# A change to a kernel

A Trainium2 kernel in Tile. Each change is traced through the code before it is run; then its result is given, and at the end why.

## The inputs

From the reference program:

~~~python
kernel_name = 'mk_hybrid_d1_jaxref_r4_fc7ed8'
~~~

The reference program's inputs, by name, type and shape:

~~~text
L0_attn_a_query: float32 [2, 1024, 512]
L0_attn_a_Wq: float32 [512, 512]
L0_attn_a_Wk: float32 [512, 512]
L0_attn_a_Wv: float32 [512, 512]
L0_attn_a_Wout: float32 [512, 512]
L0_attn_a_lambda_q1: float32 [16]
L0_attn_a_lambda_k1: float32 [16]
L0_attn_a_lambda_q2: float32 [16]
L0_attn_a_lambda_k2: float32 [16]
L0_attn_a_rms_weight: float32 [32]
L0_attn_b_ln_w: float32 [512]
L0_attn_b_ln_b: float32 [512]
L0_attn_b_W_in: float32 [512, 1536]
L0_attn_b_b_in: float32 [1536]
L0_attn_b_W_out: float32 [512, 512]
L0_attn_b_b_out: float32 [512]
L0_ffn_router_w: float32 [8, 512]
L0_ffn_down_w: float32 [8, 16, 512]
L0_ffn_up_w: float32 [8, 512, 16]
~~~

## The kernel

This version passes the check below. Parts that the changes do not touch are left out, as marked.

~~~python
import math
from contextlib import ExitStack
import numpy as np
import concourse.bass as bass
import concourse.tile as tile
from concourse import mybir
from concourse.masks import make_identity
from concourse._compat import with_exitstack
F32 = mybir.dt.float32
AF = mybir.ActivationFunctionType
ALU = mybir.AluOpType
AX = mybir.AxisListType
PSUM = bass.MemoryType.PSUM
P = 128
NB, T, E = 2, 1024, 512
NT = NB * T
JT = T // P
NTILE = NT // P
EC = E // P
NH, HD = 16, 16
NQ = 4
NE, NI = 8, 16
LAMBDA_INIT = 0.8 - 0.6 * math.exp(-0.3 * 12)
EPS = 1e-5
NEG = -1e30
def constants():
    f = np.float32
    t = np.arange(T, dtype=f)
    def tiled(a):
        return np.ascontiguousarray(a.reshape(JT, P, -1).transpose(1, 0, 2).reshape(P, -1))
    inv = (f(1.0) / np.power(f(10000.0), np.arange(0, HD, 2, dtype=f) / f(HD))).astype(f)
    fr = np.outer(t, inv).astype(f)
    rope_a = np.concatenate([tiled(np.cos(fr)), tiled(np.sin(fr)), tiled(-np.sin(fr))], axis=1).astype(f)
    rot = E // 2
    inv = (f(1.0) / np.power(f(10000.0), np.arange(0, rot, 2, dtype=f) / f(rot))).astype(f)
    fr = (t[:, None] * inv[None, :]).astype(f)
    rope_b = np.concatenate([tiled(np.cos(fr)), tiled(np.sin(fr))], axis=1).astype(f)
    x = np.linspace(0.0, 1.0, T // 2 + 1)
    taps = np.fft.irfft(np.exp(-0.5 * (x / 0.15) ** 2), n=T)
    lag = (128 * np.arange(JT)[None, :, None] + np.arange(P)[None, None, :] - np.arange(P)[:, None, None]) % T
    filt_k = taps[lag].reshape(P, JT * P).astype(f)
    tri = np.tile(np.tril(np.ones((NE, NE), f), -1).reshape(1, -1), (P, 1))
    return {"c_rope_a": rope_a, "c_rope_b": rope_b, "c_filt": filt_k, "c_tri": tri}
@with_exitstack
def hybrid_layer_kernel(ctx: ExitStack, tc: tile.TileContext, i: dict, out: bass.AP):
# ... lines 46 to 48 left out
    const = ctx.enter_context(tc.tile_pool(name="const", bufs=1))
    stat = ctx.enter_context(tc.tile_pool(name="stat", bufs=4))
    x_dram = i["query"].rearrange("b (j p) e -> p (b j) e", p=P)
    out_v = out.rearrange("b (j p) e -> p (b j) e", p=P)
    ident = const.tile([P, P], F32, tag="ident", name="ident")
    make_identity(nc, ident)
    def rsqrt(v, n, key):
        r0 = stat.tile([P, n], F32, tag=f"r0_{n}", name=f"r0_{key}")
        nc.scalar.activation(r0, v, AF.Ln)
        nc.scalar.activation(r0, r0, AF.Exp, scale=-0.5)
        t = stat.tile([P, n], F32, tag=f"rt_{n}", name=f"rt_{key}")
        nc.vector.scalar_tensor_tensor(t, v, -0.5, r0, ALU.mult, ALU.mult)
        nc.vector.tensor_mul(t, t, r0)
        r = stat.tile([P, n], F32, tag=f"rr_{n}", name=f"rr_{key}")
        nc.vector.scalar_tensor_tensor(r, t, 1.5, r0, ALU.add, ALU.mult)
        return r
    def norm_stats(srcs, key):
        n = len(srcs)
        mv = stat.tile([P, n, 2], F32, tag=f"mv_{n}", name=f"mv_{key}")
        for k, s in enumerate(srcs):
            st = stat.tile([P, 6], F32, tag="bnst", name=f"bn_{key}_{k}")
            nc.vector.bn_stats(st, s)
            nc.vector.bn_aggr(mv[:, k, :], st)
        v = stat.tile([P, n], F32, tag=f"var_{n}", name=f"var_{key}")
        nc.vector.tensor_scalar_add(v, mv[:, :, 1], EPS)
        return mv, rsqrt(v, n, key)
    def normalize(dst, src, mv, rstd, k):
        nc.vector.tensor_scalar(
            dst, src, mv[:, k, 0:1], rstd[:, k : k + 1], ALU.subtract, ALU.mult
        )
    PLACE = [4, 5, 6, 7, 3, 2, 1, 0]
    late = ctx.enter_context(ExitStack())
    with ExitStack() as sa:
        keep = sa.enter_context(tc.tile_pool(name="keep", bufs=1))
        a_sb = [keep.tile([P, JT, E], F32, tag=f"a{b}", name=f"a_{b}") for b in range(NB)]
        wrms = keep.tile([P, 1], F32, tag="wrms", name="wrms")
        neg_lam = keep.tile([P, 1], F32, tag="neg_lam", name="neg_lam")
        with ExitStack() as sp:
            early = ExitStack()
            wa = early.enter_context(tc.tile_pool(name="wa", bufs=1, side="right"))
            proj = early.enter_context(tc.tile_pool(name="proj", bufs=2, side="right"))
            big = sp.enter_context(tc.tile_pool(name="big", bufs=1))
            tally = sp.enter_context(tc.tile_pool(name="tally", bufs=2))
            work = sp.enter_context(tc.tile_pool(name="work", bufs=2))
            ps_s = sp.enter_context(tc.tile_pool(name="ps_s", bufs=3, space=PSUM))
            ps_m = sp.enter_context(tc.tile_pool(name="ps_m", bufs=2, space=PSUM))
            def misc(name):
                return ps_m.tile([P, 512], F32, tag="misc", name=name)
            def spare(name):
                return ps_s.tile([P, 2, 512], F32, tag="s", name=name)[:, 0, :]
            xin = {}
            def load_x(n):
                xin[n] = proj.tile([P, E], F32, tag="xin", name=f"xin_{n}", bufs=4)
                nc.sync.dma_start(xin[n], x_dram[:, n, :])
            for n in range(4):
                load_x(n)
            rope_a = wa.tile([P, 3, JT, HD // 2], F32, tag="rope_a", name="rope_a_sb")
            nc.sync.dma_start(rope_a, i["c_rope_a"].rearrange("p (s j f) -> p s j f", s=3, j=JT))
            wqkv = wa.tile([P, EC, NQ, 384], F32, tag="wqkv", name="wqkv")
            for qt in range(NQ):
                for w, name in enumerate(("Wq", "Wk", "Wv")):
                    nc.sync.dma_start(
                        wqkv[:, :, qt, w * P : (w + 1) * P],
                        i[name][:, qt * P : (qt + 1) * P].rearrange("(c p) f -> p c f", p=P),
                    )
                if qt == 0:
                    for n in range(4, JT):
                        load_x(n)
            for k in range(4):
                nc.sync.dma_start(wrms[32 * k : 32 * k + 32, :], i["rms_weight"].rearrange("(p o) -> p o", o=1))
            lam_in = wa.tile([P, 4, HD], F32, tag="lam_in", name="lam_in")
            for k, name in enumerate(("lambda_q1", "lambda_q2", "lambda_k1", "lambda_k2")):
                nc.sync.dma_start(lam_in[:, k, :], i[name].partition_broadcast(P))
            wdr = const.tile([P, EC, P + NE], F32, tag="wdr", name="wdr_sb")
            nc.sync.dma_start(wdr, i["w_dr"].rearrange("(c p) f -> p c f", p=P))
            wup = const.tile([P, E], F32, tag="wup", name="wup_sb")
            nc.sync.dma_start(wup, i["w_up"])
            tri = const.tile([P, NE, NE], F32, tag="tri", name="tri_sb")
            nc.sync.dma_start(tri, i["c_tri"].rearrange("p (e f) -> p e f", e=NE))
            mask = big.tile([P, T], F32, tag="mask", name="mask")
            nc.gpsimd.memset(mask, 0.0)
            nc.gpsimd.affine_select(
                out=mask[:, T - P : T],
                in_=mask[:, T - P : T],
# ... lines 133 to 139 left out
            for k in range(2):
                qp = wa.tile([P, 16, 32], F32, tag=f"qkpad{k}", name=f"qkpad{k}")
                nc.gpsimd.memset(qp, 0.0)
                qkpads.append(qp)
            vals = [big.tile([P, JT, P], F32, tag=f"v{k}", name=f"v{k}") for k in range(3)]
            lp = wa.tile([P, 2, HD], F32, tag="lp", name="lp")
            nc.vector.tensor_mul(lp, lam_in[:, 0:2, :], lam_in[:, 2:4, :])
            ls = wa.tile([P, 2], F32, tag="ls", name="ls")
# ... lines 148 to 154 left out
            def norm(b, g):
                xs = [xin[b * JT + 2 * g + k] for k in range(2)]
                mv, rstd = norm_stats(xs, f"a{b}_{g}")
                for k in range(2):
                    normalize(xs[k], xs[k], mv, rstd, k)
            def spread(b, j, bank):
                if j == 0:
                    xnT[b] = wa.tile([P, EC, T], F32, tag="xnT", name=f"xnT_{b}")
                xt = xin[b * JT + j]
                tp = bank(f"xnTp_{b}_{j}")
                for c in range(EC):
                    nc.tensor.transpose(tp[:, c * P : (c + 1) * P], xt[:, c * P : (c + 1) * P], ident)
                nc.scalar.copy(xnT[b][:, :, j * P : (j + 1) * P], tp.rearrange("p (c q) -> p c q", c=EC))
            qkT = {}
            COS, SIN, NSIN = range(3)
            def project(b, qt, j, bank, lo=0, hi=384):
                pp = bank(f"qkv_{b}_{qt}_{j}_{lo}")
                for c in range(EC):
                    nc.tensor.matmul(
                        pp[:, lo:hi],
                        xnT[b][:, c, j * P : (j + 1) * P],
                        wqkv[:, c, qt, lo:hi],
                        start=(c == 0),
                        stop=(c == EC - 1),
                    )
                if hi == 384:
                    nc.scalar.copy(vals[(b * NQ + qt) % 3][:, j, :], pp[:, 256:384])
                if lo == 256:
                    return
                key = f"{b}_{qt}_{j}"
                raw = proj.tile([P, 16, HD // 2, 2], F32, tag="raw", name=f"raw_{key}")
                nc.scalar.copy(raw, pp[:, 0:256].rearrange("p (g f s) -> p g f s", g=16, s=2))
                cos = rope_a[:, COS, j, None, :, None].to_broadcast([P, 16, HD // 2, 2])
                sin = rope_a[:, SIN, j, None, :].to_broadcast([P, 16, HD // 2])
                nsin = rope_a[:, NSIN, j, None, :].to_broadcast([P, 16, HD // 2])
                rb = proj.tile([P, 16, HD // 2, 2], F32, tag="rb", name=f"rb_{key}")
                nc.gpsimd.tensor_mul(rb[:, :, :, 0], raw[:, :, :, 1], nsin)
                nc.gpsimd.tensor_mul(rb[:, :, :, 1], raw[:, :, :, 0], sin)
                nc.gpsimd.tensor_mul(raw, raw, cos)
                nc.gpsimd.tensor_add(
                    qkpads[j % 2][:, :, 0:HD],
                    raw.rearrange("p g f s -> p g (f s)"),
                    rb.rearrange("p g f s -> p g (f s)"),
                )
            def turn(b, qt, j, bank):
                if j == 0:
                    qkT[b, qt] = big.tile([P, 2, 2, T], F32, tag="qkT", name=f"qkT_{b}_{qt}", bufs=2)
                tp = bank(f"qkTp_{b}_{qt}_{j}")
                qp = qkpads[j % 2]
                for c in range(4):
                    nc.tensor.transpose(
                        tp[:, c * P : (c + 1) * P],
                        qp[:, 4 * c : 4 * c + 4, :].rearrange("p g f -> p (g f)"),
                        ident,
                    )
                nc.scalar.copy(
                    qkT[b, qt][:, :, :, j * P : (j + 1) * P], tp.rearrange("p (s k q) -> p s k q", s=2, k=2)
                )
            PHASES = []
            for h in range(2):
                for e in range(4):
                    PHASES.append([(h, 7 - e, 5 * h + e, 0)] + ([(h, e - 1, 5 * h + e, 1)] if e else []))
            PHASES.insert(4, [(0, 3, 4, 1), (1, 3, 9, 1)])
            NP = len(PHASES)
            units = [(b, qt, blk) for b in range(NB) for qt in range(NQ) for blk in range(2)]
            NU = len(units)
            least, sums = {}, {}
            weights, turned = {}, {}
            held = {}
            def scores(n, ph):
                b, qt, blk = units[n]
                t = qkT[b, qt]
                rows = PHASES[ph]
                if ph == 0:
                    least[n] = tally.tile([P, 10, 2, 2], F32, tag="least", name=f"least_{n}")
                    sums[n] = [
                        tally.tile([P, 10, 2], F32, tag=f"sums{mm}", name=f"sums{mm}_{n}")
                        for mm in range(2)
                    ]
                    nc.gpsimd.memset(sums[n][0], 1.0)
                key = f"{n}_{ph}"
                s = [ps_s.tile([P, T], F32, tag="s", name=f"s{mm}_{key}") for mm in range(2)]
                ps = [
                    work.tile([P, T], F32, tag=f"p{mm}", name=f"p{mm}_{key}", bufs=(4, 2)[mm])
                    for mm in range(2)
                ]
                pieces, spans, at = [], [], 0
                for h, j, e, side in rows:
                    w = P * (j + 1)
                    spans.append((at, w, e, side))
                    for s0 in range(0, w, 512):
                        pieces.append((h, j, at + s0, s0, min(512, w - s0)))
                    at += w
                assert at == T
                for h, j, c0, s0, w in pieces:
                    for mm in range(2):
                        r0 = 64 * h + 32 * mm
                        nc.tensor.matmul(
                            s[mm][:, c0 : c0 + w],
                            t[r0 : r0 + HD, 0, blk, j * P : (j + 1) * P],
                            t[r0 : r0 + HD, 1, blk, s0 : s0 + w],
                            start=True,
                            stop=True,
                        )
                held[n, ph] = s, ps, spans
            def exponentials(n, ph):
                s, ps, spans = held[n, ph]
                for mm in range(2):
                    for c0, w, e, side in spans:
                        low = least[n][:, e, side, mm : mm + 1]
                        sv = s[mm][:, c0 : c0 + w]
                        nc.vector.tensor_tensor_reduce(
                            sv, sv, mask[:, T - w : T], -(HD**-0.5), 3.0e38, ALU.add, ALU.min, low
                        )
                    for c0, w, e, side in spans:
                        low = least[n][:, e, side, mm : mm + 1]
                        sv = s[mm][:, c0 : c0 + w]
                        nc.scalar.activation(
                            ps[mm][:, c0 : c0 + w],
                            sv,
                            AF.Exp,
                            bias=low,
                            scale=-1.0,
                            accum_out=sums[n][mm][:, e, side : side + 1],
                        )
            def join(n, ph):
                _, ps, spans = held.pop((n, ph))
                key = f"{n}_{ph}"
                (e0, i0), (e1, i1) = spans[0][2:], spans[-1][2:]
                if len(spans) == 1:
                    pick = (slice(None), slice(e0, e0 + 1), i0)
                elif e0 == e1:
                    pick = (slice(None), e0, slice(0, 2))
                else:
                    pick = (slice(None), slice(e0, e1 + 1, e1 - e0), 1)
                ratio = tally.tile([P, 2], F32, tag="ratio", name=f"ratio_{key}", bufs=4)
                rv = ratio[:, 0 : len(spans)]
                nc.vector.reciprocal(rv, sums[n][1][pick])
                nc.vector.scalar_tensor_tensor(rv, sums[n][0][pick], neg_lam, rv, ALU.mult, ALU.mult)
                for k, (c0, w, e, side) in enumerate(spans):
                    nc.vector.scalar_tensor_tensor(
                        ps[0][:, c0 : c0 + w],
                        ps[1][:, c0 : c0 + w],
                        ratio[:, k : k + 1],
                        ps[0][:, c0 : c0 + w],
                        ALU.mult,
                        ALU.add,
                    )
                weights[n, ph] = ps[0]
            def transpose(n, ph, half):
                if half == 0:
                    dt = work.tile([P, JT, P], F32, tag="dt", name=f"dt_{n}_{ph}", bufs=7)
                    k = 0
                    for h, j, _, _ in PHASES[ph]:
                        for kk in range(j + 1):
                            turned[n, h, j, kk] = (dt, k)
                            k += 1
                    weights[n, ph] = (weights[n, ph], dt)
                d, dt = weights[n, ph]
                tp = misc(f"dtp_{n}_{ph}_{half}")
                for k in range(4):
                    c0 = 512 * half + k * P
                    nc.tensor.transpose(tp[:, k * P : (k + 1) * P], d[:, c0 : c0 + P], ident)
                nc.scalar.copy(dt[:, 4 * half : 4 * half + 4, :], tp.rearrange("p (k q) -> p k q", k=4))
            def weigh(n, h):
                b, qt, blk = units[n]
                po = misc(f"po_{n}_{h}")
                col = 32 * (2 * blk + h)
                order = [[(7 - g, k) for k in range(8 - g)] + [(g, k) for k in range(g + 1)] for g in range(4)]
                for step in range(JT + 1):
                    for g in range(4):
                        j, k = order[g][step]
                        dt, at = turned[n, h, j, k]
                        c0 = 0 if j >= 4 else P
                        nc.tensor.matmul(
                            po[32 * g : 32 * g + 32, c0 : c0 + P],
                            vals[(b * NQ + qt) % 3][:, k, col : col + 32],
                            dt[:, at, :],
                            start=(k == 0),
                            stop=(k == j),
                            tile_position=(0, 32 * g),
                        )
                oT = work.tile([P, 2 * P], F32, tag="oT", name=f"oT_{n}_{h}")
                nc.scalar.copy(oT, po[:, 0 : 2 * P])
                turned[n, h] = oT
            def finish(n, h):
                key = f"{n}_{h}"
                oT = turned[n, h]
                tp = misc(f"oTp_{key}")
                for k in range(2):
                    nc.tensor.transpose(tp[:, k * P : (k + 1) * P], oT[:, k * P : (k + 1) * P], ident)
                turned[n, h] = tp
            def place(n, h):
                b, qt, blk = units[n]
                key = f"{n}_{h}"
                tp = turned[n, h]
                rec = tally.tile([P, 5, 2], F32, tag="rec", name=f"rec_{key}")
                nc.vector.reciprocal(rec, sums[n][0][:, 5 * h : 5 * h + 5, :])
                col = 32 * (4 * qt + 2 * blk + h)
                for side in range(2):
                    nc.vector.tensor_mul(
                        a_sb[b][:, 4 * side : 4 * side + 4, col : col + 32],
                        tp[:, side * P : (side + 1) * P].rearrange("p (g f) -> p g f", g=4),
                        rec[:, side : side + 4, side, None].to_broadcast([P, 4, 32]),
                    )
            small, large = {}, {}
            def at(which, t, what, *args):
                which.setdefault(t, []).append((what, args))
            def do(which, t):
                for what, args in which.pop(t, ()):
                    what(*args)
            for n in range(NU):
                t = n * NP
                nxt = n // 2 + 1
                if nxt < NB * NQ:
                    b, qt = divmod(nxt, NQ)
                    for k, (t_in, t_turn, t_v) in enumerate(((0, 3, 3), (1, 4, 4), (4, 6, 6), (5, 8, 8))):
                        j = 4 * (n % 2) + k
                        if qt == 0:
                            if j % 2 == 0:
                                for q in range(2):
                                    at(large, t + t_in - 12 + q, load_x, b * JT + j + q)
                                at(large, t + t_in - 4, norm, b, j // 2)
                            at(small, t + t_in - 1, spread, b, j, misc)
                        at(large, t + t_in, project, b, qt, j, misc, 0, 256)
                        at(large, t + t_v, project, b, qt, j, misc, 256, 384)
                        at(small, t + t_turn, turn, b, qt, j, misc)
                for h, (t_sum, t_end) in enumerate(((7, 8), (NP + 2, NP + 3))):
                    at(large, t + t_sum, weigh, n, h)
                    at(small, t + t_end, finish, n, h)
                    at(large, t + t_end, place, n, h)
            ordered = {mybir.EngineType.PE, mybir.EngineType.DVE, mybir.EngineType.Activation}
            with tc.manual_schedule(engines=ordered):
                for j in range(JT):
                    if j % 2 == 0:
                        norm(0, j // 2)
                    spread(0, j, spare)
                for j in range(JT + 1):
                    if j < JT:
                        project(0, 0, j, spare)
                    if j >= 1:
                        turn(0, 0, j - 1, spare)
                for t in range(NU * NP + 4):
                    now, last, old = (divmod(t - k, NP) if 0 <= t - k < NU * NP else None for k in range(3))
                    if now:
                        scores(*now)
# ... lines 401 to 409 left out
                    if t == (NU - 2) * NP:
                        early.close()
                        xpool = late.enter_context(
                            tc.tile_pool(name="xpool", bufs=1, side="right", reuse_waits="tile")
                        )
                        x_sb = xpool.tile([P, NTILE, E], F32, tag="x", name="x_sb")
                        for g in range(4):
                            nc.sync.dma_start(x_sb[:, 4 * g : 4 * g + 4, :], x_dram[:, 4 * g : 4 * g + 4, :])
                        mixw = sa.enter_context(
                            tc.tile_pool(name="mixw", bufs=1, side="right", reuse_waits="tile")
                        )
                        filt = mixw.tile([P, JT, P], F32, tag="filt", name="filt_sb")
                        nc.sync.dma_start(filt, i["c_filt"].rearrange("p (d q) -> p d q", d=JT))
                        wout = mixw.tile([P, EC, E], F32, tag="wout", name="wout_sb")
                        nc.sync.dma_start(wout, i["Wout"].rearrange("(c p) f -> p c f", p=P))
                        for c in range(EC):
                            nc.gpsimd.tensor_scalar_mul(wout[:, c, :], wout[:, c, :], wrms)
                assert not small and not large
        with ExitStack() as sb:
            wb = sb.enter_context(tc.tile_pool(name="wb", bufs=1, reuse_waits="tile"))
            work = sb.enter_context(tc.tile_pool(name="workb", bufs=2, reuse_waits="tile"))
            ps_w = sb.enter_context(tc.tile_pool(name="ps_w", bufs=6, space=PSUM))
            ps_t = sb.enter_context(tc.tile_pool(name="ps_t", bufs=2, space=PSUM))
            def load_b(name, src, shape):
                t = wb.tile(shape, F32, tag=name, name=f"{name}_sb")
                nc.sync.dma_start(t, src)
                return t
            win = wb.tile([P, EC, 3 * E], F32, tag="win", name="win_sb")
            for c in range(EC):
                nc.sync.dma_start(win[:, c, :], i["W_in"][c * P : (c + 1) * P, :])
            lnw = load_b("lnw", i["ln_w"].rearrange("(c p) -> p c", p=P), [P, EC])
            lnb = load_b("lnb", i["ln_b"].rearrange("(c p) -> p c", p=P), [P, EC])
            rope_b = load_b(
                "rope_b", i["c_rope_b"].rearrange("p (s j f) -> p s j f", s=2, j=JT), [P, 2, JT, E // 4]
            )
            wob = load_b("wob", i["W_out"].rearrange("(c p) f -> p c f", p=P), [P, EC, E])
            bias = wb.tile([P, 3 * E], F32, tag="bias", name="bias_sb")
            nc.sync.dma_start(bias, i["b_in"].partition_broadcast(P))
            bout = wb.tile([P, E], F32, tag="bout", name="bout_sb")
            nc.sync.dma_start(bout, i["b_out"].partition_broadcast(P))
            one = wb.tile([P, 1], F32, tag="one", name="one")
            nc.gpsimd.memset(one, 1.0)
            def wide(name):
                return ps_w.tile([P, 512], F32, tag="wide", name=name)
            def w2k(name, tag, bufs=2):
                return work.tile([P, E], F32, tag=tag, name=name, bufs=bufs)
            def transposed(dst, src, key):
                tp = ps_t.tile([P, 512], F32, tag="tp", name=f"tp_{key}")
                for c in range(EC):
                    nc.tensor.transpose(tp[:, c * P : (c + 1) * P], src[:, c * P : (c + 1) * P], ident)
                nc.scalar.copy(dst, tp.rearrange("p (c q) -> p c q", c=EC))
            def moments(n, key):
                st = stat.tile([P, 6], F32, tag="bnst", name=f"bn_{key}")
                nc.vector.bn_stats(st, x_sb[:, n, :])
                mv = stat.tile([P, 2], F32, tag="mv", name=f"mv_{key}")
                nc.vector.bn_aggr(mv, st)
                return mv
            ys, yns, yTs = {}, {}, {}
            def filtered(n):
                b, j = divmod(n, JT)
                y = wide(f"y_{n}")
                for k in range(JT):
                    nc.tensor.matmul(
                        y, filt[:, (j - k) % JT, :], a_sb[b][:, PLACE[k], :], start=(k == 0), stop=(k == JT - 1)
                    )
                sq = w2k(f"sq_{n}", "sq", bufs=1)
                nc.scalar.activation(sq, y, AF.Square)
                ms = stat.tile([P, NH], F32, tag="ms", name=f"ms_{n}")
# ... lines 478 to 481 left out
                nc.vector.tensor_mul(
                    yns[n].rearrange("p (h f) -> p h f", h=NH),
                    y.rearrange("p (h f) -> p h f", h=NH),
                    r[:, :, None].to_broadcast([P, NH, 2 * HD]),
                )
            def mixed(n):
                yT = work.tile([P, EC, P], F32, tag="yT", name=f"yT_{n}", bufs=1)
                transposed(yT, yns[n], f"y{n}")
                yTs[n] = yT
            def projected(n):
                z = wide(f"z_{n}")
                for c in range(EC):
                    nc.tensor.matmul(z, yTs[n][:, c, :], wout[:, c, :], start=(c == 0), stop=(c == EC - 1))
                nc.vector.tensor_add(x_sb[:, n, :], x_sb[:, n, :], z)
            scales, xns, xTs, hidden, acts = {}, {}, {}, {}, {}
            def expert_norm(ns, which):
                key = f"f{which}_{ns[0]}"
                g = len(ns)
                mv = stat.tile([P, g, 2], F32, tag=f"mv_{g}", name=f"mv_{key}")
                for k, n in enumerate(ns):
                    st = stat.tile([P, 6], F32, tag="bnst", name=f"bn_{key}_{k}")
                    nc.vector.bn_stats(st, x_sb[:, n, :])
                    nc.vector.bn_aggr(mv[:, k, :], st)
                v = stat.tile([P, g], F32, tag=f"var_{g}", name=f"var_{key}")
                nc.vector.tensor_scalar_add(v, mv[:, :, 1], EPS)
                r = rsqrt(v, g, key)
                if g == 1:
                    xns[n] = w2k(f"xn_{key}", "xn")
                    nc.vector.tensor_scalar(xns[n], x_sb[:, n, :], mv[:, 0, 0:1], r, ALU.subtract, ALU.mult)
                    return
                shift = stat.tile([P, g], F32, tag=f"shift_{g}", name=f"shift_{key}")
                nc.vector.scalar_tensor_tensor(shift, mv[:, :, 0], -1.0, r, ALU.mult, ALU.mult)
                for k, n in enumerate(ns):
                    scales[n] = r[:, k : k + 1], shift[:, k : k + 1]
            def expert_turn(ns, which):
                for n in ns:
                    if n in scales:
                        r, shift = scales.pop(n)
                        xns[n] = w2k(f"xn_g{n}", "xn")
                        nc.scalar.activation(xns[n], x_sb[:, n, :], AF.Identity, bias=shift, scale=r)
                    key = f"f{which}_{n}"
                    xTs[n] = work.tile([P, EC, P], F32, tag="fxT", name=f"xT_{key}", bufs=4)
                    transposed(xTs[n], xns.pop(n), key)
            def expert_hidden(ns, which):
                key = f"f{which}_{ns[0]}"
                hidden[key] = banks = []
                for k0 in range(0, len(ns), 2):
                    part = ns[k0 : k0 + 2]
                    hr = wide(f"hr_{key}_{k0}")[:, 0 : len(part) * (P + NE)]
                    hr = hr.rearrange("p (k f) -> p k f", k=len(part))
                    for k, n in enumerate(part):
                        xT = xTs.pop(n)
                        for c in range(EC):
                            nc.tensor.matmul(
                                hr[:, k, :], xT[:, c, :], wdr[:, c, :], start=(c == 0), stop=(c == EC - 1)
                            )
                    banks.append((slice(k0, k0 + len(part)), hr[:, :, 0:P], hr[:, :, P : P + NE]))
            def expert_gate(ns, which):
                key = f"f{which}_{ns[0]}"
                g = len(ns)
                banks = hidden.pop(key)
                sg = work.tile([P, 4, P], F32, tag="sg", name=f"sg_{key}")[:, 0:g, :]
                mx = stat.tile([P, g], F32, tag=f"mx_{g}", name=f"mx_{key}")
                w = stat.tile([P, g, NE], F32, tag=f"gw_{g}", name=f"gw_{key}")
                for ks, h, logits in banks:
                    nc.vector.tensor_scalar_max(sg[:, ks, :], h, -88.0)
                    nc.vector.tensor_reduce(mx[:, ks], logits, AX.X, ALU.max)
                    nc.vector.tensor_sub(
                        w[:, ks, :], logits, mx[:, ks, None].to_broadcast([P, ks.stop - ks.start, NE])
                    )
                nc.scalar.activation(w, w, AF.Exp)
                nc.scalar.activation(sg, sg, AF.Exp, scale=-1.0)
                nc.scalar.activation(sg, sg, AF.Ln, bias=one)
                nc.scalar.activation(sg, sg, AF.Exp, scale=-1.0)
                sm = stat.tile([P, g], F32, tag=f"sm_{g}", name=f"sm_{key}")
                nc.vector.tensor_reduce(sm, w, AX.X, ALU.add)
                nc.vector.reciprocal(sm, sm)
                nc.vector.tensor_mul(w, w, sm[:, :, None].to_broadcast([P, g, NE]))
                other = w[:, :, None, :].to_broadcast([P, g, NE, NE])
                own = w[:, :, :, None].to_broadcast([P, g, NE, NE])
                both = work.tile([P, 2, 4, NE, NE], F32, tag="xn", name=f"ranks_{key}")
                gt, eq = both[:, 0, 0:g], both[:, 1, 0:g]
                nc.vector.tensor_tensor(gt, other, own, ALU.is_gt)
                nc.vector.tensor_tensor(eq, other, own, ALU.is_equal)
                nc.vector.tensor_mul(eq, eq, tri[:, None, :, :].to_broadcast([P, g, NE, NE]))
                nc.vector.tensor_add(gt, gt, eq)
                rank = stat.tile([P, g, NE], F32, tag=f"rank_{g}", name=f"rank_{key}")
                nc.vector.tensor_reduce(rank, gt, AX.X, ALU.add)
                gate = stat.tile([P, g, NE], F32, tag=f"gate_{g}", name=f"gate_{key}")
# ... lines 571 to 573 left out
                sgv = sg.rearrange("p k (e f) -> p k e f", e=NE)
                nc.vector.tensor_mul(sgv, sgv, gate[:, :, :, None].to_broadcast([P, g, NE, NI]))
                acts[key] = sg
            def expert_back(ns, which):
                key = f"f{which}_{ns[0]}"
                g = len(ns)
                sg = acts.pop(key)
                tp = ps_t.tile([P, 4, P], F32, tag="tp", name=f"atp_{key}")[:, 0:g, :]
                for k in range(g):
                    nc.tensor.transpose(tp[:, k, :], sg[:, k, :], ident)
                aT = work.tile([P, 4, P], F32, tag="aT", name=f"aT_{key}", bufs=1)[:, 0:g, :]
                nc.scalar.copy(aT, tp)
                acts[key] = aT
            def expert_up(ns, which):
                key = f"f{which}_{ns[0]}"
                aT = acts.pop(key)
                for k, n in enumerate(ns):
                    po = wide(f"po_{key}_{k}")
                    nc.tensor.matmul(po, aT[:, k, :], wup, start=True, stop=True)
                    nc.vector.tensor_add(x_sb[:, n, :], x_sb[:, n, :], po)
                    if which == 1:
                        nc.sync.dma_start(out_v[:, n, :], x_sb[:, n, :])
            def prepare():
                lnb_w = work.tile([P, EC, P], F32, tag="hT", name="lnb_w", bufs=1)
                nc.vector.tensor_copy(lnb_w, lnb[:, :, None].to_broadcast([P, EC, P]))
                for s in range(3):
                    pb = wide(f"pbias_{s}")
                    for c in range(EC):
                        nc.tensor.matmul(
                            pb, lnb_w[:, c, :], win[:, c, s * E : (s + 1) * E], start=(c == 0), stop=(c == EC - 1)
                        )
                    nc.vector.tensor_add(bias[:, s * E : (s + 1) * E], bias[:, s * E : (s + 1) * E], pb)
                for c in range(EC):
                    nc.gpsimd.tensor_scalar_mul(win[:, c, :], win[:, c, :], lnw[:, c : c + 1])
            hns, hTs, qkvs, QTs, acc, wss = {}, {}, {}, {}, {}, {}
            def attn_norm(n):
                key = f"b{n}"
                mv = moments(n, key)
                v = stat.tile([P, 2], F32, tag="var_b", name=f"var_{key}")
# ... lines 613 to 622 left out
            def attn_turn(n):
                hTs[n] = work.tile([P, EC, P], F32, tag="hT", name=f"hT_b{n}", bufs=1)
                transposed(hTs[n], hns.pop(n), f"b{n}")
            def rope(t, j, key):
                left = t[:, 0 : E // 2].rearrange("p (f s) -> p f s", s=2)
                cos = rope_b[:, 0, j, :, None].to_broadcast([P, E // 4, 2])
                sin = rope_b[:, 1, j, :]
                ra = work.tile([P, E // 4, 2], F32, tag="ra", name=f"ra_{key}")
                rb = work.tile([P, E // 4, 2], F32, tag="rb", name=f"rb_{key}")
                nc.vector.tensor_mul(ra, left, cos)
                nc.vector.scalar_tensor_tensor(rb[:, :, 0], left[:, :, 1], -1.0, sin, ALU.mult, ALU.mult)
                nc.gpsimd.tensor_mul(rb[:, :, 1], left[:, :, 0], sin)
                nc.gpsimd.tensor_add(left, ra, rb)
            def attn_qkv(n, s):
                b, j = divmod(n, JT)
                key = f"{'qkv'[s]}{n}"
                if s == 2:
                    n2 = stat.tile([P, 1], F32, tag="n2", name=f"n2_{n}")
# ... lines 641 to 652 left out
                if s == 2:
                    nc.gpsimd.tensor_mul(t, t, qkvs[n, 1])
                    if j == 0:
                        acc[b] = work.tile([P, E], F32, tag="acc", name=f"acc_{b}", bufs=1)
# ... lines 657 to 659 left out
            def attn_q(n):
                QTs[n] = work.tile([P, EC, P], F32, tag="QT", name=f"QT_{n}", bufs=9)
                transposed(QTs[n], qkvs[n, 0], f"q{n}")
            def attn_sum(b):
                pc = wide(f"pc_{b}")
                for c in range(EC):
                    nc.tensor.matmul(pc[:, c : c + 1], acc[b][:, c * P : (c + 1) * P], one, start=True, stop=True)
                col = stat.tile([P, EC], F32, tag="acol", name=f"acol_{b}")
                nc.vector.tensor_copy(col, pc[:, 0:EC])
                wss[b] = work.tile([P, EC, E], F32, tag="ws", name=f"ws_{b}", bufs=1)
                for c in range(EC):
                    nc.vector.tensor_scalar_mul(wss[b][:, c, :], wob[:, c, :], col[:, c : c + 1])
            def attn_out(n):
                py = wide(f"py_{n}")
                for c in range(EC):
                    nc.tensor.matmul(py, QTs[n][:, c, :], wss[n // JT][:, c, :], start=(c == 0), stop=(c == EC - 1))
                nc.vector.tensor_add(x_sb[:, n, :], x_sb[:, n, :], py)
# ... lines 677 to 680 left out
                    def due(what, lag, *args, listed=False):
                        n = t - lag
                        if 0 <= n < NTILE:
                            what([n] if listed else n, *args)
# ... lines 685 to 755 left out
def kernel(**inputs):
# ... lines 757 to 771 left out
    args = {
        k[3:]: nc.dram_tensor(k, a.shape, mybir.dt.from_np(a.dtype), kind="ExternalInput").ap()
        for k, a in arrays.items()
    }
    out = nc.dram_tensor("out_dram", (NB, T, E), F32, kind="ExternalOutput").ap()
# ... lines 777 to 781 left out
~~~

## The check

Each version is built for the chip and then run in the instruction-level simulator with its race detector on. The run must end, and the outputs must be finite and agree with the reference within bounds. A version can fail by a data race, a semaphore race, a deadlock, NaN or inf, wrong values, a read of memory that it has not written, or a refusal by the build. The simulator fills memory that was never written with NaN and refuses most reads of bytes that still belong to an earlier tile. Tile gives a tile its slot at its first write; tiles of one tag take their slots in the order in which the code first writes them, while other ready work may be reordered; a deadlock over slots is found when the kernel is built.

## Change 1, to the kernel above

~~~diff
--- before.py
+++ after.py
@@ -76,7 +76,7 @@
         nc.vector.tensor_scalar(
             dst, src, mv[:, k, 0:1], rstd[:, k : k + 1], ALU.subtract, ALU.mult
         )
-    PLACE = [4, 5, 6, 7, 3, 2, 1, 0]
+    PLACE = [2, 7, 6, 5, 4, 3, 1, 0]
     late = ctx.enter_context(ExitStack())
     with ExitStack() as sa:
         keep = sa.enter_context(tc.tile_pool(name="keep", bufs=1))
@@ -210,28 +210,29 @@
                 nc.scalar.copy(
                     qkT[b, qt][:, :, :, j * P : (j + 1) * P], tp.rearrange("p (s k q) -> p s k q", s=2, k=2)
                 )
+            def entry(h, j):
+                return 2 * PLACE[j] + h
             PHASES = []
-            for h in range(2):
-                for e in range(4):
-                    PHASES.append([(h, 7 - e, 5 * h + e, 0)] + ([(h, e - 1, 5 * h + e, 1)] if e else []))
-            PHASES.insert(4, [(0, 3, 4, 1), (1, 3, 9, 1)])
+            for e in range(4):
+                for h in range(2):
+                    PHASES.append([(h, 7 - e)] + ([(1 - h, e - 1)] if e else []))
+            PHASES.append([(0, 3), (1, 3)])
             NP = len(PHASES)
             units = [(b, qt, blk) for b in range(NB) for qt in range(NQ) for blk in range(2)]
             NU = len(units)
             least, sums = {}, {}
             weights, turned = {}, {}
             held = {}
+            SYNC = mybir.DependencyInfo(mybir.DependencyClass.Sync, mybir.DependencyReason.DATA)
             def scores(n, ph):
                 b, qt, blk = units[n]
                 t = qkT[b, qt]
                 rows = PHASES[ph]
                 if ph == 0:
-                    least[n] = tally.tile([P, 10, 2, 2], F32, tag="least", name=f"least_{n}")
+                    least[n] = tally.tile([P, 16, 2], F32, tag="least", name=f"least_{n}")
                     sums[n] = [
-                        tally.tile([P, 10, 2], F32, tag=f"sums{mm}", name=f"sums{mm}_{n}")
-                        for mm in range(2)
+                        tally.tile([P, 16], F32, tag=f"sums{mm}", name=f"sums{mm}_{n}") for mm in range(2)
                     ]
-                    nc.gpsimd.memset(sums[n][0], 1.0)
                 key = f"{n}_{ph}"
                 s = [ps_s.tile([P, T], F32, tag="s", name=f"s{mm}_{key}") for mm in range(2)]
                 ps = [
@@ -239,35 +240,44 @@
                     for mm in range(2)
                 ]
                 pieces, spans, at = [], [], 0
-                for h, j, e, side in rows:
+                for h, j in rows:
                     w = P * (j + 1)
-                    spans.append((at, w, e, side))
+                    spans.append((at, w, entry(h, j)))
                     for s0 in range(0, w, 512):
-                        pieces.append((h, j, at + s0, s0, min(512, w - s0)))
+                        pieces.append((s0, h, j, at + s0, min(512, w - s0)))
                     at += w
                 assert at == T
-                for h, j, c0, s0, w in pieces:
+                second, relay = [], None
+                for s0, h, j, c0, w in sorted(pieces):
+                    if s0 and len(rows) > 1:
+                        relay = nc.sync.nop()
+                        for ins in second:
+                            tc.add_manual_dep(relay.ins, ins, SYNC, reason="one bank, two heads")
                     for mm in range(2):
                         r0 = 64 * h + 32 * mm
-                        nc.tensor.matmul(
+                        ins = nc.tensor.matmul(
                             s[mm][:, c0 : c0 + w],
                             t[r0 : r0 + HD, 0, blk, j * P : (j + 1) * P],
                             t[r0 : r0 + HD, 1, blk, s0 : s0 + w],
                             start=True,
                             stop=True,
                         )
+                        if relay is not None:
+                            tc.add_manual_dep(ins.ins, relay.ins.name, SYNC, reason="one bank, two heads")
+                        elif c0 >= 512:
+                            second.append(ins.ins.name)
                 held[n, ph] = s, ps, spans
             def exponentials(n, ph):
                 s, ps, spans = held[n, ph]
                 for mm in range(2):
-                    for c0, w, e, side in spans:
-                        low = least[n][:, e, side, mm : mm + 1]
+                    for c0, w, e in spans:
+                        low = least[n][:, e, mm : mm + 1]
                         sv = s[mm][:, c0 : c0 + w]
                         nc.vector.tensor_tensor_reduce(
                             sv, sv, mask[:, T - w : T], -(HD**-0.5), 3.0e38, ALU.add, ALU.min, low
                         )
-                    for c0, w, e, side in spans:
-                        low = least[n][:, e, side, mm : mm + 1]
+                    for c0, w, e in spans:
+                        low = least[n][:, e, mm : mm + 1]
                         sv = s[mm][:, c0 : c0 + w]
                         nc.scalar.activation(
                             ps[mm][:, c0 : c0 + w],
@@ -275,23 +285,19 @@
                             AF.Exp,
                             bias=low,
                             scale=-1.0,
-                            accum_out=sums[n][mm][:, e, side : side + 1],
+                            accum_out=sums[n][mm][:, e : e + 1],
                         )
             def join(n, ph):
                 _, ps, spans = held.pop((n, ph))
                 key = f"{n}_{ph}"
-                (e0, i0), (e1, i1) = spans[0][2:], spans[-1][2:]
-                if len(spans) == 1:
-                    pick = (slice(None), slice(e0, e0 + 1), i0)
-                elif e0 == e1:
-                    pick = (slice(None), e0, slice(0, 2))
-                else:
-                    pick = (slice(None), slice(e0, e1 + 1, e1 - e0), 1)
+                entries = [e for _, _, e in spans]
+                step = entries[-1] - entries[0] or 1
+                pick = (slice(None), slice(entries[0], entries[-1] + 1, step))
                 ratio = tally.tile([P, 2], F32, tag="ratio", name=f"ratio_{key}", bufs=4)
                 rv = ratio[:, 0 : len(spans)]
                 nc.vector.reciprocal(rv, sums[n][1][pick])
                 nc.vector.scalar_tensor_tensor(rv, sums[n][0][pick], neg_lam, rv, ALU.mult, ALU.mult)
-                for k, (c0, w, e, side) in enumerate(spans):
+                for k, (c0, w, _) in enumerate(spans):
                     nc.vector.scalar_tensor_tensor(
                         ps[0][:, c0 : c0 + w],
                         ps[1][:, c0 : c0 + w],
@@ -305,7 +311,7 @@
                 if half == 0:
                     dt = work.tile([P, JT, P], F32, tag="dt", name=f"dt_{n}_{ph}", bufs=7)
                     k = 0
-                    for h, j, _, _ in PHASES[ph]:
+                    for h, j in PHASES[ph]:
                         for kk in range(j + 1):
                             turned[n, h, j, kk] = (dt, k)
                             k += 1
@@ -316,16 +322,28 @@
                     c0 = 512 * half + k * P
                     nc.tensor.transpose(tp[:, k * P : (k + 1) * P], d[:, c0 : c0 + P], ident)
                 nc.scalar.copy(dt[:, 4 * half : 4 * half + 4, :], tp.rearrange("p (k q) -> p k q", k=4))
-            def weigh(n, h):
+            PARTS = [
+                (0, 3, [[(0, 7, 0)], [(1, 7, 0)], [(0, 6, 0), (0, 0, P)], [(1, 6, 0), (1, 0, P)]]),
+                (
+                    3,
+                    8,
+                    [
+                        [(0, 5, 0), (0, 3, P)],
+                        [(1, 5, 0), (1, 3, P)],
+                        [(0, 4, 0), (0, 2, P), (0, 1, 2 * P)],
+                        [(1, 4, 0), (1, 2, P), (1, 1, 2 * P)],
+                    ],
+                ),
+            ]
+            def weigh(n, part):
                 b, qt, blk = units[n]
-                po = misc(f"po_{n}_{h}")
-                col = 32 * (2 * blk + h)
-                order = [[(7 - g, k) for k in range(8 - g)] + [(g, k) for k in range(g + 1)] for g in range(4)]
-                for step in range(JT + 1):
-                    for g in range(4):
-                        j, k = order[g][step]
+                _, _, groups = PARTS[part]
+                po = misc(f"po_{n}_{part}")
+                order = [[(h, j, c0, k) for h, j, c0 in g for k in range(j + 1)] for g in groups]
+                for blocks in zip(*order):
+                    for g, (h, j, c0, k) in enumerate(blocks):
                         dt, at = turned[n, h, j, k]
-                        c0 = 0 if j >= 4 else P
+                        col = 32 * (2 * blk + h)
                         nc.tensor.matmul(
                             po[32 * g : 32 * g + 32, c0 : c0 + P],
                             vals[(b * NQ + qt) % 3][:, k, col : col + 32],
@@ -334,29 +352,31 @@
                             stop=(k == j),
                             tile_position=(0, 32 * g),
                         )
-                oT = work.tile([P, 2 * P], F32, tag="oT", name=f"oT_{n}_{h}")
-                nc.scalar.copy(oT, po[:, 0 : 2 * P])
-                turned[n, h] = oT
-            def finish(n, h):
-                key = f"{n}_{h}"
-                oT = turned[n, h]
-                tp = misc(f"oTp_{key}")
-                for k in range(2):
-                    nc.tensor.transpose(tp[:, k * P : (k + 1) * P], oT[:, k * P : (k + 1) * P], ident)
-                turned[n, h] = tp
-            def place(n, h):
+                full = P * (part + 1)
+                oT = work.tile([P, 3 * P], F32, tag="oT", name=f"oT_{n}_{part}")
+                nc.scalar.copy(oT[:, 0:full], po[:, 0:full])
+                nc.scalar.copy(oT[64:P, full : full + P], po[64:P, full : full + P])
+                turned[n, part] = oT
+            def finish(n, part):
+                oT = turned[n, part]
+                tp = misc(f"oTp_{n}_{part}")
+                full = P * (part + 1)
+                for c0 in range(0, full, P):
+                    nc.tensor.transpose(tp[:, c0 : c0 + P], oT[:, c0 : c0 + P], ident)
+                nc.tensor.transpose(tp[:, full : full + 64], oT[64:P, full : full + P], ident[64:P, 64:P])
+                turned[n, part] = tp
+            def place(n, part):
                 b, qt, blk = units[n]
-                key = f"{n}_{h}"
-                tp = turned[n, h]
-                rec = tally.tile([P, 5, 2], F32, tag="rec", name=f"rec_{key}")
-                nc.vector.reciprocal(rec, sums[n][0][:, 5 * h : 5 * h + 5, :])
-                col = 32 * (4 * qt + 2 * blk + h)
-                for side in range(2):
-                    nc.vector.tensor_mul(
-                        a_sb[b][:, 4 * side : 4 * side + 4, col : col + 32],
-                        tp[:, side * P : (side + 1) * P].rearrange("p (g f) -> p g f", g=4),
-                        rec[:, side : side + 4, side, None].to_broadcast([P, 4, 32]),
-                    )
+                tp = turned[n, part]
+                lo, hi, _ = PARTS[part]
+                rec = tally.tile([P, 5, 2], F32, tag="rec", name=f"rec_{n}_{part}")[:, 0 : hi - lo, :]
+                nc.vector.reciprocal(rec, sums[n][0][:, 2 * lo : 2 * hi].rearrange("p (r h) -> p r h", h=2))
+                col = 32 * (4 * qt + 2 * blk)
+                nc.vector.tensor_mul(
+                    a_sb[b][:, lo:hi, col : col + 64].rearrange("p r (h f) -> p r h f", h=2),
+                    tp[:, 0 : 64 * (hi - lo)].rearrange("p (r h f) -> p r h f", h=2, f=32),
+                    rec[:, :, :, None].to_broadcast([P, hi - lo, 2, 32]),
+                )
             small, large = {}, {}
             def at(which, t, what, *args):
                 which.setdefault(t, []).append((what, args))
~~~

### Trace

1. Hunks in order.
- `PLACE` becomes `[2, 7, 6, 5, 4, 3, 1, 0]`; read by `entry` and `filtered`.
- `PHASES` reordered, rows now `(h, j)`; `entry(h, j) = 2*PLACE[j] + h`.
- `least` is [P,16,2], `sums` [P,16]; the memset of `sums[n][0]` goes.
- `scores`: pieces sorted by `s0`; `nc.sync.nop()` relay with manual dependencies; the two banks of each `s[mm]`.
- `exponentials`, `join`, `transpose`: new indices.
- `PARTS`, `weigh`, `finish`, `place`: work by part, not head; `po`, `oT` [P,384], `tp`, `rec`, `a_sb`.
- The schedule `enumerate(((7, 8), (NP + 2, NP + 3)))` is unchanged.

2. Phases, NP = 9. ph0 (0,7); ph1 (1,7); ph2 (0,6),(1,0); ph3 (1,6),(0,0); ph4 (0,5),(1,1); ph5 (1,5),(0,1); ph6 (0,4),(1,2); ph7 (1,4),(0,2); ph8 (0,3),(1,3). Widths: 1024, 896+128, 768+256, 640+384, 512+512, so `assert at == T` holds. All 16 (h, j) pairs occur once.

3. Does the removed memset leave unwritten entries? Entries 2*PLACE[j]+h cover 0..15 exactly, each written by `accum_out`. Part 0 reads `sums[n][0][:, 0:6]`: PLACE 0,1,2 are j = 7,6,0, written in ph0–3. Part 1 reads 6:16. The memset was the tile's first write; that role passes to the ph0 activation, still in code order with `bufs=2`. No unwritten column is read.

4. `pick` in `join`. ph0: entries [0], step `0 or 1` = 1, slice(0,1). ph2: entry(0,6)=2, entry(1,0)=5, slice(2,6,3) gives 2,5. ph3: 3, 4, step 1. ph4: 6 and 2*7+1=15, step 9. ph5: 7, 14. ph6: 8, 13. ph7: 9, 12. ph8: 10, 11. Every step is positive and `ratio[:, k]` follows span order.

5. Are two row tiles ordered when they write one PSUM bank? The Trainium skill, "PSUM — Partial Sum Buffer", states that matmuls of different row tiles must not access one bank at once and that software has to separate them. `s[mm]` spans bank A (columns 0–511) and bank B (512–1023); the row tile is `r0 = 64*h + 32*mm`.
- ph2 pieces: (0,0,6,0,512), (0,1,0,896,128), (512,0,6,512,384). The first writes A from head 0. The second writes B from head 1 and, with `c0 >= 512` and `relay` None, both its matmuls enter `second`. The third has `s0` = 512 and two rows, so the relay waits on `second`, and both matmuls into B from head 0 wait on the relay.
- ph3 sorted: (0,0,0,896,128), (0,1,6,0,512), (512,1,6,512,384): the same pattern with heads swapped.
- ph6: (0,0,4,0,512), (0,1,2,640,384), (512,0,4,512,128); 640+384 = 1024 stays inside B, and the relay fires.
- ph8: both `s0` = 0; head 0 in A, head 1 in B, no shared bank, no relay.
- ph0, ph1: one row tile per `s[mm]`.
The page warns that an increment on a trailing nop of the producing engine is no completion signal. Here the nop is on SP and waits on the matmuls themselves through a Sync edge, so that case does not arise. Each matmul is `start=True, stop=True`; a later start clears bits, not data.

6. Can the relay block the SP queue? SP is not in `ordered`. In the loop over t, the DMAs on SP are `load_x` (tag `xin`, bufs=4) and the late loads after `early.close()`. `at(large, t + t_in - 12 + q, load_x, ...)` applies for qt == 0, nxt = 4, n = 6, 7. Pairs load at t = 42,43; 46,47; 51,52; 55,56; `spread` frees them at 53,54; 57,58; 62,63; 66,67. The load at 51 needs the slot freed at 53, whose PE work follows the score matmuls at 52 (n=5, ph7), which need a relay. An SP stream in pure code order would form a cycle: load(51), relay(52), PE(52), spread(53), load(51). Only PE, DVE and ACT are pinned; Tile gives the slot at the first write and may reorder other ready work, so relay(52), which is ready while the load has no slot, can precede it. The late loads at t = 126 wait on readers of `wa`, last used at t = 13*9+8 = 125, earlier than any relay behind them. The cycle is avoidable rather than forced; it remains the open risk.

7. `weigh` timing and `dt` slots. Part 0 at t+7 needs the `dt` of ph0–3; part 1 at t+11 needs ph4–8. The old h=0 at t+7 needed ph0–4 and h=1 needed ph4–8, so `turned` keys exist no later than before. The lines calling `transpose` are left out. Live `dt`: before part 1 of unit n, ph4–8 (5) plus next unit's ph0, at most ph1: 7, equal to `bufs=7`. Before part 0: ph0–5 at most, 6.

8. `weigh` accumulation. Part 0 lengths: 8, 8, 7+1, 7+1. Part 1: 6+4, 6+4, 5+3+2, 5+3+2 = 10. `zip` truncates nothing. Each g owns quadrant `po[32*g : 32*g+32]`, and its groups run one after another, so a new `start` clears bits only after the previous group has stopped. All use row tile 0 with K = 128.

9. `oT` copies. Part 0: `full` = 128; columns 0:128 are written in all quadrants; columns 128:256 only by g = 2, 3, and the copy reads `po[64:P, 128:256]`. Part 1: `full` = 256; 0:256 written by all four; 256:384 only by g = 2, 3, matching `po[64:P, 256:384]`. Both copies are on ScalarE with matching partitions. Growth is 512 B per buffer.

10. `finish`. The last transpose takes `oT[64:P, full:full+P]`, [64,128], with `ident[64:P, 64:P]`, a 64×64 identity on the same partitions, and gives [128,64]. This is a row tile at partition 64 following full-array transposes into the same bank `tp`. The PSUM page's measured collision concerns row tiles of one tiling mode. A full-array transpose occupies rows 64–127 as well, and the Trainium skill, "TensorE: Matmul & The Clock Gate", states that weight loads overlap running matmuls across differing row groups and that matmuls start and end in program order. The row groups overlap here, so the concurrent case of step 5 is not formed; a stricter detector remains a small risk.

11. Values in `place`. Part 0 `tp` columns: (0,7),(1,7),(0,6),(1,6), then (0,0),(1,0): r = 0,1,2 are j = 7,6,0, and PLACE[7]=0, PLACE[6]=1, PLACE[0]=2. 192 columns are read, 192 written. Part 1: (0,5),(1,5),(0,4),(1,4); (0,3),(1,3),(0,2),(1,2); (0,1),(1,1): slots 3..7 are j = 5,4,3,2,1, and PLACE[5]=3, [4]=4, [3]=5, [2]=6, [1]=7. 320 columns. `rec[r,h]` is entry 2*(lo+r)+h. Columns `col : col+64` hold h = 0, 1 at 32*(4qt+2blk+h). `filtered` reads `a_sb[b][:, PLACE[k], :]`, token tile k. One PSUM input only.

12. Weighing. Indices, coverage and values agree throughout. The riskiest new access is two heads writing bank B of `s[mm]`, closed by `tc.add_manual_dep(ins.ins, relay.ins.name, SYNC, ...)` together with the edges from `second`. Residual risks are the SP ordering of step 6 and the half-height transpose of step 10; neither is certain. The version is expected to pass.

Verdict before the run: it passes the check (chance of passing: 66 in 100).

### Result

The version passed the check.

## Why change 1 passed

A near version failed with a data race:

~~~text
PsumBankConflict: PSUM bank conflict (core 0): PE WRITE(s0_0_2_495) and the earlier PE WRITE(s0_0_2_495) both use PSUM bank 5, partitions 0-31, and nothing orders them: the earlier instruction is PE instruction #115 and engine PE is only synchronized with PE instructions through #107. PSUM collision: two Tensor Engine matmuls from different row tiles (stationary operands at SBUF partitions 64 and 0, tiling mode 32x128) write the same PSUM bank quadrant (partitions 0-127 and 0-127) without ordering. The PE array runs different row tiles of one tiling mode concurrently; on trn2 this is NRT error 1004 (PSUM_COLLISION) at 4 or more fp32 columns per matmul and silently wrong sums at 1-2 columns.
[cut]
~~~

From that version to this one:

~~~diff
--- before.py
+++ after.py
@@ -224,4 +224,5 @@
             weights, turned = {}, {}
             held = {}
+            SYNC = mybir.DependencyInfo(mybir.DependencyClass.Sync, mybir.DependencyReason.DATA)
             def scores(n, ph):
                 b, qt, blk = units[n]
@@ -247,8 +248,13 @@
                     at += w
                 assert at == T
+                second, relay = [], None
                 for s0, h, j, c0, w in sorted(pieces):
+                    if s0 and len(rows) > 1:
+                        relay = nc.sync.nop()
+                        for ins in second:
+                            tc.add_manual_dep(relay.ins, ins, SYNC, reason="one bank, two heads")
                     for mm in range(2):
                         r0 = 64 * h + 32 * mm
-                        nc.tensor.matmul(
+                        ins = nc.tensor.matmul(
                             s[mm][:, c0 : c0 + w],
                             t[r0 : r0 + HD, 0, blk, j * P : (j + 1) * P],
@@ -257,4 +263,8 @@
                             stop=True,
                         )
+                        if relay is not None:
+                            tc.add_manual_dep(ins.ins, relay.ins.name, SYNC, reason="one bank, two heads")
+                        elif c0 >= 512:
+                            second.append(ins.ins.name)
                 held[n, ph] = s, ps, spans
             def exponentials(n, ph):
~~~

The new `PHASES` rows `[(h, 7 - e)] + [(1 - h, e - 1)]` put two heads into one score tile `s[mm]`. In phase 2 the sorted pieces include (h=1, `c0` 896, width 128) followed by (h=0, `c0` 512, width 384); both lie in columns 512–1023, one 2 KiB bank. For mm=0, `r0 = 64 * h + 32 * mm` is 64, then 0.

The near version's message names tile `s0_0_2_495` (mm 0, unit 0, phase 2), stationary partitions 64 and 0, tiling mode 32x128, so this is the pair: the only other piece of that tile, (h=0, `c0` 0, width 512), lies in the first bank. The rule stands in the message and in the Trainium skill, "PSUM — Partial Sum Buffer": matmuls from different row tiles of one tiling mode must not write one bank quadrant unsynchronised. PE program order does not separate them.

The passing version collects the `c0 >= 512` matmuls in `second`, makes `relay = nc.sync.nop()` wait on them with `SYNC`, and makes the later matmuls wait through `tc.add_manual_dep(ins.ins, relay.ins.name, SYNC, ...)`. This fires in phases 2–7.

The kernel before the change needed no relay: its two-row phases used one `h`, and the two-head phase `[(0, 3, 4, 1), (1, 3, 9, 1)]` split at column 512, one bank each, as phase 8 does now. A chip run was not run.

The trace in hindsight. The forecast was right. Step 5 decided it: it found bank B shared by two heads and the Sync edges closing it, the conflict the near version reports for phase 2.

Steps 6 and 7 rested on left-out lines: step 6's timing of `do(small, t)` and `do(large, t)` against `scores`, and step 7's count of live `dt` tiles. Step 6 also took it that Tile can place the relay ahead of a slotless `load_x`. Step 10 inferred that the 64-row transpose is safe.

The pass settles, for the build and simulator, that the SP relay forms no cycle, `bufs=7` suffices and the half-height transpose raises no bank conflict. On the chip these were not run.

To carry over. When a change packs matmuls whose stationary operands start at different SBUF partitions (here two heads) into one PSUM tile, list each piece's columns per 2 KiB bank. Wherever two row tiles of one tiling mode share a bank quadrant, look for a semaphore-backed edge or an explicit drain between them, since PE program order does not suffice.
